# A change to a kernel

A Trainium2 kernel in raw Bass. Each change is traced through the code before it is run; then its result is given, and at the end why.

## The inputs

From the reference program:

~~~python
kernel_name = 'mk_flamingo_gated_d1_seqx_r8_7c6253'
~~~

The reference program's inputs, by name, type and shape:

~~~text
x: float32 [64, 64, 256]
ctx_2048: float32 [64, 64, 256]
pos_BxS2: int32 [64, 64]
itok_BxS_4096_4607: int32 [64, 64]
g_xattn: float32 [1]
g_ffn: float32 [1]
L0_xattn_Wq: float32 [2048, 256]
L0_xattn_Wk: float32 [512, 256]
L0_xattn_Wv: float32 [512, 256]
L0_xattn_Wo: float32 [256, 2048]
L0_xattn_q_norm_w: float32 [128]
L0_xattn_k_norm_w: float32 [128]
L0_ffn_w_router: float32 [256, 8]
L0_ffn_w_gate: float32 [8, 256, 176]
L0_ffn_w_up: float32 [8, 256, 176]
L0_ffn_w_down: float32 [8, 176, 256]
L0_ffn_ws_gate: float32 [256, 352]
L0_ffn_ws_up: float32 [256, 352]
L0_ffn_ws_down: float32 [352, 256]
~~~

## The kernel

This version passes the check below. Parts that the changes do not touch are left out, as marked.

~~~python
import concourse.bass as bass
from concourse import mybir
from contextlib import ExitStack
import numpy as np
F32 = mybir.dt.float32
F32R = mybir.dt.float32r
I32 = mybir.dt.int32
U32 = mybir.dt.uint32
BF16 = mybir.dt.bfloat16
ALU = mybir.AluOpType
ACT = mybir.ActivationFunctionType
AX = mybir.AxisListType
# ... lines 13 to 44 left out
def need(eng, sem, count):
    if not isinstance(count, int) or count > 0:
        eng.wait_ge(sem, count)
# ... lines 48 to 53 left out
def flamingo(nc, x, ctxT, posx, posc, invf, g_xattn, g_ffn, q_w, k_w, wq, wkv, wo, wr, wg, wd, out):
    ctx = ExitStack()
    with ctx:
# ... lines 57 to 95 left out
        assert stage_at[0] <= cursor[0] and EFC == 2 and REST <= AGAIN
        stage_end = cursor[0]
# ... lines 98 to 100 left out
        phase_end = cursor[0]
        wo_at = list(cursor)
        wo_s = parts("wo", [P, H, D])
        wo_end = cursor[0]
        turn_at = list(cursor)
# ... lines 106 to 110 left out
        turn_end = cursor[0]
        routed_at = list(cursor)
# ... lines 113 to 117 left out
        routed_end = cursor[0]
        ring_at = list(cursor)
        kv_in = [parts(f"kv_in{p}", [P, DC, 4, S]) for p in range(2)]
        ring_end = cursor[0]
        free_at = list(cursor)
# ... lines 123 to 131 left out
        early_at = list(cursor)
        qT = sb("qT", [P, NB, REP, S], F32)
        kT = sb("kT", [P, NB, P], F32)
        probs = sb("probs", [P, REP, P], F32)
        pT = sb("pT", [P, NB, REP * S], F32)
        aT = parts("aT", [P, REP, NB, S])
        early_end = cursor[0]
        row_max = sb("row_max", [P, REP], F32)
        neg_max = [sb(f"neg_max{p}", [P, REP], F32) for p in range(2)]
        row_sum = [sb(f"row_sum{p}", [P, REP], F32) for p in range(2)]
        row_inv = [sb(f"row_inv{p}", [P, REP], F32) for p in range(2)]
        late_at = list(cursor)
        free_end = cursor[0]
        CH = 8
        NCH = 2 * TILES // CH
        X0 = NCH // 2
        turn_p = sb("turn_p", [P, CH, HALF], F32, stage_at)
        pos_f = sb("pos_f", [P, 2 * TILES], F32, stage_at)
        sincos = [sb(f"sincos{c}", [P, CH, 2, HALF], F32,
                     early_at if c in (0, X0) else stage_at if c == 2 else None) for c in range(NCH)]
        invf_s = sb("invf_s", [P, HALF], F32, early_at)
        pos_i = sb("pos_i", [P, 2 * TILES], I32, early_at)
        assert early_at[0] <= early_end and cursor[0] <= nc.sbuf_usable_end, (early_at, early_end, cursor)
        wg_s = [sb("wg_hi", [P, DC, GU], F32R, phase_at), wg_lo]
        wd_s = [sb("wd_hi", [P, DN, D], F32R, phase_at), wd_lo]
        assert phase_at[0] <= phase_end and stage_at[0] <= stage_end, (phase_at, phase_end, stage_at, stage_end)
        y_n = [sb(f"y_n{p}", [P, D], F32, late_at) for p in range(2)]
        yT_both = [sb(f"yT{p}", [P, 2, DC, P], F32R, late_at) for p in range(2)]
        yT = [[yT_both[p][:, a, :, :] for a in (HI, LO)] for p in range(2)]
        below = sb("below", [P, P], F32R, late_at)
        ones = sb("ones", [P, P], F32R, late_at)
        below_f = sb("below_f", [P, P], F32, late_at)
        zeros = sb("zeros", [P, D], F32, late_at)
        logits = sb("logits", [P, E], F32, late_at)
        top_v = sb("top_v", [P, 8], F32, late_at)
        top_i = sb("top_i", [P, 8], U32, late_at)
        top_f = sb("top_f", [P, TOPK], F32, late_at)
        lead = sb("lead", [P, 1], F32, late_at)
        lead_t = sb("lead_t", [P, 1], F32, late_at)
        share = sb("share", [P, TOPK], F32, late_at)
        pick = sb("pick", [P, TOPK, E], F32, late_at)
        mask = sb("mask", [P, E], F32R, late_at)
        seen = sb("seen", [P, E], F32R, late_at)
        ranked = sb("ranked", [P, TOPK, E], F32, late_at)
        rank = sb("rank", [P, TOPK], F32, late_at)
        row_f = sb("row_f", [P, TOPK], F32, late_at)
        row_i = [sb(f"row_i{p}", [P, TOPK], I32, late_at) for p in range(2)]
        w_all = sb("w_all", [P, TILES, TOPK], F32, late_at)
        e_all = sb("e_all", [P, TILES, TOPK], F32, late_at)
        rank_all = sb("rank_all", [P, TILES, TOPK], F32, late_at)
        count = sb("count", [P, E], F32, late_at)
        first_pad = sb("first_pad", [P, E], I32, late_at)
        full = sb("full", [P, E], F32, late_at)
        upto = [sb(f"upto{n}", [P, E], F32, late_at) for n in range(4)]
        slot_no = sb("slot_no", [P, SLOTS], F32, late_at)
        s_expert, s_first, s_valid, s_row, s_a, s_b = [sb(n, [P, SLOTS], F32, late_at) for n in (
            "s_expert", "s_first", "s_valid", "s_row", "s_a", "s_b")]
        slot_expert = sb("slot_expert", [P, SLOTS], I32, late_at)
        slot_row = sb("slot_row", [P, SLOTS], I32, late_at)
        yS_both = [sb(f"yS{r}", [P, 2, DC, P], F32R, late_at if r < RING // 2 else ring_at) for r in range(RING)]
        yS = [[yS_both[r][:, a, :, :] for a in (HI, LO)] for r in range(RING)]
        assert late_at[0] <= nc.sbuf_usable_end and ring_at[0] <= ring_end, (late_at, ring_at, ring_end)
        past = sb("past", [P, SLOTS, E], F32, free_at)
        past_w = sb("past_w", [P, SLOTS, E], F32, free_at)
        at_e = sb("at_e", [P, TILES * TOPK, E], F32, free_at)
        at_w = sb("at_w", [P, TILES * TOPK, E], F32, free_at)
        at_s = sb("at_s", [P, TILES * TOPK], F32, free_at)
        at_f = sb("at_f", [P, TILES * TOPK], F32, free_at)
        at_all = sb("at_all", [P, TILES, TOPK], I32, free_at)
        s_in = [sb(f"s_in{p}", [P, D], F32, free_at) for p in range(2)]
        sT = [parts(f"sT{p}", [P, DC, P], free_at) for p in range(2)]
        s_silu = [sb(f"s_silu{p}", [P, F], F32, free_at) for p in range(2)]
        s_hid = [sb(f"s_hid{p}", [P, EFW], F32, free_at) for p in range(2)]
        s_hT = [parts(f"s_hT{p}", [P, EFC, P], free_at) for p in range(2)]
        s_out = [sb(f"s_out{p}", [P, D], F32, free_at) for p in range(2)]
        x1_all = sb("x1_all", [P, TILES, D], F32, wo_at)
        silu = [sb(f"silu{p}", [P, FS], F32, turn_at) for p in range(2)]
        hid = [sb(f"hid{p}", [P, FW], F32, turn_at) for p in range(2)]
        hT = parts("hT", [P, FC, P], turn_at)
        o_out = [sb(f"o_out{p}", [P, D], F32, turn_at) for p in range(2)]
        routed = [[sb(f"routed{r}{j}", [P, D], F32, routed_at) for j in range(TOPK)] for r in range(ROUTED_RING)]
        assert wo_at[0] <= wo_end and turn_at[0] <= turn_end and routed_at[0] <= routed_end, (
            wo_at, wo_end, turn_at, turn_end, routed_at, routed_end)
        assert free_at[0] <= free_end, (free_at, free_end)
        trig = nc.dram_tensor("trig_scratch", (2, TILES, P, 2, HALF), F32, kind="Internal").ap()
        x1_dram = nc.dram_tensor("x1_scratch", (TILES, P, D), F32, kind="Internal").ap()
        yT_dram = nc.dram_tensor("yT_scratch", (TILES, P, 2 * D), F32, kind="Internal").ap()
        xs_dram = nc.dram_tensor("xs_scratch", (E * STRIDE, D), F32, kind="Internal").ap()
        ys_dram = nc.dram_tensor("ys_scratch", (SLOTS * P, D), F32, kind="Internal").ap()
        def bank(name):
            return ctx.enter_context(nc.psum_tensor(name, [P, 512], F32))
        b_q, b_kv, b_qT, b_kT, b_sc, b_pT, b_aT, b_o = [
            bank(n) for n in ("b_q", "b_kv", "b_qT", "b_kT", "b_sc", "b_pT", "b_aT", "b_o")]
        b_count = b_pT
        b_sg, b_shT, b_sT, b_sy = [b_q, b_kv], [b_qT, b_kT], [b_sc, b_pT], [b_aT, b_o]
        b_early, b_late = (b_q, b_kv, b_qT, b_sc), (b_q, b_sc, b_pT, b_aT)
        def sem(name):
            return ctx.enter_context(nc.semaphore(name))
        ld_pos, ld_const, ld_wq, ld_wkv, ld_w2 = map(sem, ("ld_pos", "ld_const", "ld_wq", "ld_wkv", "ld_w2"))
        ld_wo = [sem(f"ld_wo{n}") for n in range(2)]
        ld_x, ld_ctx, ld_trig, ld_res, ld_slot = [[sem(f"{n}{p}") for p in range(2)] for n in (
            "ld_x", "ld_ctx", "ld_trig", "ld_res", "ld_slot")]
        ld_yS = [sem(f"ld_yS{r}") for r in range(RING // 2)]
        ld_routed = [sem(f"ld_routed{r}") for r in range(ROUTED_RING)]
        ld_x1 = [sem(f"ld_x1_{q}") for q in range(2)]
        ld_wr, st_yT, st_xs, st_pad = map(sem, ("ld_wr", "st_yT", "st_xs", "st_pad"))
        st_trig_first, st_trig = map(sem, ("st_trig_first", "st_trig"))
        st_x1, st_ys, st_out = [[sem(f"{n}{p}") for p in range(2)] for n in ("st_x1", "st_ys", "st_out")]
        consts_set, pos_ready, wsin_ready, sin_ready, gates_ready = map(sem, (
            "consts_set", "pos_ready", "wsin_ready", "sin_ready", "gates_ready"))
        step_v, angle_v, step_p, angle_p = map(sem, ("step_v", "angle_v", "step_p", "angle_p"))
        abs_ready = sem("abs_ready")
        w_hi, w_lo, wo_lo = map(sem, ("w_hi", "w_lo", "wo_lo"))
        q_done, kv_done, qT_done, kT_done, sc_done, pT_done, aT_done, o_done, xT_done = map(sem, (
            "q_done", "kv_done", "qT_done", "kT_done", "sc_done", "pT_done", "aT_done", "o_done", "xT_done"))
        q_sq, k_sq, q_out, exp_done, pT_out, aT_hi, x_hi, ctx_hi = map(sem, (
            "q_sq", "k_sq", "q_out", "exp_done", "pT_out", "aT_hi", "x_hi", "ctx_hi"))
        (v_out, k_out, k_turned, q_turned, max_found, max_ready, inv_ready, aT_lo, stats_done, ln_var,
         x_normed, x_lo, ctx_lo, x1_ready) = map(sem, (
             "v_out", "k_out", "k_turned", "q_turned", "max_found", "max_ready", "inv_ready", "aT_lo",
             "stats_done", "ln_var", "x_normed", "x_lo", "ctx_lo", "x1_ready"))
        p_normed, p_normed2, me_done, r_ready, q_summed, q_ready, k_ready, ve_done, rstd_ready, \
            cos_ready, sin_w_ready = map(sem, (
                "p_normed", "p_normed2", "me_done", "r_ready", "q_summed", "q_ready", "k_ready",
                "ve_done", "rstd_ready", "cos_ready", "sin_w_ready"))
        (wr_hi, wr_lo, below_set, below_cut, below_ready, stats2, var2, ve2_done, rstd2_ready, y_normed, yT_done, yT_hi,
         yT_lo, lg_done, lg_copied, top_found, lead_ready, idx_found, lead_done, top_copied, share_ready, pick_ready,
         w_ready, mask_ready, rk_done, rk_read, seen_ready, rank_ready, row_f_ready, row_ready) = map(sem, (
             "wr_hi", "wr_lo", "below_set", "below_cut", "below_ready", "stats2", "var2", "ve2_done", "rstd2_ready",
             "y_normed", "yT_done", "yT_hi", "yT_lo", "lg_done", "lg_copied", "top_found", "lead_ready", "idx_found",
             "lead_done", "top_copied", "share_ready", "pick_ready", "w_ready", "mask_ready", "rk_done", "rk_read",
             "seen_ready", "rank_ready", "row_f_ready", "row_ready"))
        (w2_hi, wg_lo_done, wd_lo_done, counts_done, early_read, table_step, tables_ready) = map(
            sem, ("w2_hi", "wg_lo_done", "wd_lo_done", "counts_done", "early_read", "table_step", "tables_ready"))
        sT_done, sT_hi, sT_lo, sg_done, s_silu_done, s_hid_ready, shT_done, shT_hi, shT_lo, sy_done, s_out_ready = map(
            sem, ("sT_done", "sT_hi", "sT_lo", "sg_done", "s_silu_done", "s_hid_ready", "shT_done", "shT_hi", "shT_lo",
                  "sy_done", "s_out_ready"))
        (gate_done, up_done, silu_done, pad_done, hid_ready, hT_done, hT_hi, hT_lo, y_done, shared_ready, mix_step,
         out_ready) = map(sem, (
             "gate_done", "up_done", "silu_done", "pad_done", "hid_ready", "hT_done", "hT_hi", "hT_lo", "y_done",
             "shared_ready", "mix_step", "out_ready"))
        SPLITS, WO_SPLITS = 4 + 2, 4
        N_CONST = 11
        block = ctx.enter_context(nc.Block())
        def split_pieces():
            for c in range(4):
                yield tuple(w[:, :, 512 * c:512 * c + 512] for w in (wq_raw, *wq_s)) + (ld_wq,)
                if c == 0:
                    for d in range(DC):
                        yield tuple(w[:, d, :, :] for w in (wkv_raw, *wkv_s)) + (ld_wkv,)
            for c in range(4):
                yield tuple(w[:, 4 * c:4 * c + 4, :] for w in (wo_raw, *wo_s)) + (ld_wo[c // 2],)
        QUERY_SPLITS = (1, 4, 5, 6)
        KV_SPLITS = 3
        WG_PIECES = [(c, o) for o in range(2 * FS, GU, 2 * FS) for c in range(DC)] + [(c, 0) for c in range(DC)]
        WD_PIECES = [(o, o + 2 * EFC) for o in range(FC, DN, 2 * EFC)] + [(0, FC)]
        SHARED_G, SHARED_D = (8, 9), 4
        W2_ORDER = [("g", n) for n in SHARED_G] + [("d", SHARED_D)] + [("g", n) for n in range(4)]
        for n in range(4):
            W2_ORDER += [("d", n)] + [("g", m) for m in range(4 + 2 * n, min(6 + 2 * n, 8))]
        first_late = [t for t in range(EARLY, TILES)]
        MIX_ORDER = [t for pair in zip(range(EARLY), first_late) for t in pair] + first_late[EARLY:]
        def banks(t):
            gate, up, hT_bank, y = b_early if t < EARLY else b_late
            return gate, up, hT_bank, b_o if 6 <= t < EARLY else y
        def mixes(t):
            def by(j):
# ... lines 299 to 307 left out
        def angle_steps(nce, chunks, spare, link, settle, done):
# ... lines 309 to 312 left out
            each(lambda c, a, turn: nce.tensor_tensor(
                a, pos_f[:, c * CH:(c + 1) * CH].unsqueeze(2).to_broadcast(shape),
                invf_s[:].unsqueeze(1).to_broadcast(shape), ALU.mult))
            each(lambda c, a, turn: nce.tensor_scalar(turn, a, 1 / (2 * np.pi), ROUND, ALU.mult, ALU.add))
            each(lambda c, a, turn: nce.tensor_scalar(turn, turn, 1.0, -ROUND, ALU.mult, ALU.add))
            for part in TWO_PI:
                if spare is None:
                    each(lambda c, a, turn: nce.scalar_tensor_tensor(out=a, in0=turn, scalar=-part, in1=a, op0=ALU.mult,
                                                                     op1=ALU.add))
                else:
                    each(lambda c, a, turn: nce.tensor_scalar(spare, turn, -part, 0.0, ALU.mult, ALU.add))
                    each(lambda c, a, turn: nce.tensor_tensor(a, a, spare, ALU.add))
# ... lines 325 to 332 left out
        def _(sp):
# ... lines 334 to 366 left out
            sp.dma_start(wo_raw[:, 0:H // 2, :], wo[:, 0:H // 2, :]).then_inc(ld_wo[0], 16)
# ... lines 368 to 396 left out
            sp.dma_start(wo_raw[:, H // 2:H, :], wo[:, H // 2:H, :]).then_inc(ld_wo[1], 16)
            def pair(i, first, last):
                for p in range(2):
# ... lines 400 to 408 left out
                    if isinstance(i, int) and i == 1:
# ... lines 410 to 422 left out
            sp.wait_ge(st_xs, 16 * TOPK * (TILES - PAD_TILES))
# ... lines 424 to 439 left out
            sp.wait_ge(st_xs, 16 * TOPK * TILES)
# ... lines 441 to 467 left out
        def _(pool):
            nc.gpsimd.memset(ident[:], 0.0).then_inc(consts_set, 1)
            nc.gpsimd.memset(minus_half[:], -0.5).then_inc(consts_set, 1)
            nc.gpsimd.memset(eps_rms[:], RMS_EPS).then_inc(consts_set, 1)
            nc.gpsimd.memset(eps_ln[:], LN_EPS).then_inc(consts_set, 1)
            nc.gpsimd.memset(half_pi[:], np.pi / 2).then_inc(consts_set, 1)
            nc.gpsimd.iota(expert_no[:], pattern=[[1, E]], base=0, channel_multiplier=0,
                           allow_small_or_imprecise_dtypes=True).then_inc(consts_set, 1)
            pool.wait_ge(consts_set, 6)
            nc.gpsimd.affine_select(out=ident[:], in_=ident[:], compare_op=ALU.not_equal, fill=1.0, base=0,
                                    pattern=[[-1, P]], channel_multiplier=1).then_inc(consts_set, 1)
            steps = [0]
            def link(ins, chunks):
                steps[0] += 1
                ins.then_inc(step_p, 1)
                pool.wait_ge(step_p, steps[0])
            def angles(c):
                angle_steps(nc.gpsimd, (c,), turn_p[:], link, None, angle_p)
            def cos_table(i, p):
                pool.wait_ge(ld_trig[p], 80 * (i + 1))
                nc.gpsimd.tensor_tensor(cos_w[p][:], trig_raw[p][:, :, 0:1, :].to_broadcast([P, 3, 2, HALF]), w_cos[:],
                                        ALU.mult).then_inc(cos_ready, 1)
            def sin_table(p):
                nc.gpsimd.tensor_tensor(sin_w[p][:], trig_raw[p][:, :, 1:2, :].to_broadcast([P, 3, 2, HALF]), w_sin[:],
                                        ALU.mult).then_inc(sin_w_ready, 1)
            def layer_rstd(t, p):
                need(pool, ln_var, t + 1)
                nc.gpsimd.tensor_tensor(ln_ve[:, p:p + 1], ln_mv[:, p, 1:2], eps_ln[:], ALU.add).then_inc(ve_done, 1)
                need(pool, ve_done, t + 1)
                nc.gpsimd.tensor_tensor(ln_rstd[:, p:p + 1], ln_ve[:, p:p + 1], minus_half[:, 0:1], ALU.pow) \
                  .then_inc(rstd_ready, 1)
            def scales(n, g):
                need(pool, q_sq, n + 1)
                need(pool, k_sq, n + 1)
                nc.gpsimd.tensor_tensor(qk_me[:], qk_ms[g % 2][:], eps_rms[:, 0:REP + NB], ALU.add).then_inc(me_done, 1)
                need(pool, me_done, n + 1)
                nc.gpsimd.tensor_tensor(qk_r[g % 2][:], qk_me[:], minus_half[:, 0:REP + NB], ALU.pow).then_inc(r_ready, 1)
            def query_sum(n, g):
                need(pool, q_turned, n + 1)
                nc.gpsimd.tensor_tensor(q_rot[g % 2][:], q_rot[g % 2][:], q_sin[g % 2][:], ALU.add) \
                  .then_inc(q_summed, 1)
                need(pool, q_summed, n + 1)
                nc.gpsimd.tensor_tensor(q_rot[g % 2][:], q_rot[g % 2][:],
                                        qk_r[g % 2][:, 0:REP].unsqueeze(2).to_broadcast([P, REP, HD]), ALU.mult) \
                  .then_inc(q_ready, 1)
            def key_sum(n, g):
                need(pool, k_turned, n + 1)
                nc.gpsimd.tensor_tensor(k_rot[g % 2][:], k_rot[g % 2][:], k_sin[g % 2][:], ALU.add) \
                  .then_inc(k_ready, 1)
            def layer_rstd2(t):
                need(pool, var2, t + 1)
                nc.gpsimd.tensor_tensor(ln2_ve[:], ln2_mv[:, 1:2], eps_ln[:], ALU.add).then_inc(ve2_done, 1)
                need(pool, ve2_done, t + 1)
                nc.gpsimd.tensor_tensor(ln2_rstd[:], ln2_ve[:], minus_half[:, 0:1], ALU.pow).then_inc(rstd2_ready, 1)
            def scatter(t, p, j):
                nc.gpsimd.indirect_dma_start(out=xs_dram[:, :],
                                             out_offset=bass.IndirectOffsetOnAxis(ap=row_i[p][:, j:j + 1], axis=0),
                                             in_=y_n[p][:], in_offset=None).then_inc(st_xs, 16)
            layer_rstd(0, 0)
            pool.wait_ge(pos_ready, 1)
            for c in CHUNKS_P[:2]:
                angles(c)
            pool.wait_ge(wsin_ready, 1)
            cos_table(0, 0)
            sin_table(0)
            def wo_lo_part(n):
                raw, hi, lo, loaded = list(split_pieces())[n]
                pool.wait_ge(w_hi, n + 1)
                nc.gpsimd.tensor_tensor(lo, raw, hi.bitcast(F32), ALU.subtract).then_inc(wo_lo, 1)
            wo_lo_part(SPLITS)
            scales(0, 0)
            query_sum(0, 0)
            wo_lo_part(SPLITS + 1)
            key_sum(0, 0)
            def pair(i, first, last):
                for u in range(2 * KVH):
                    p, g = divmod(u, KVH)
                    t, n = 2 * i + p, 8 * i + u
                    end = last and p == 1
                    if not (end and g == 3):
                        scales(n + 1, g + 1)
                        query_sum(n + 1, g + 1)
                        if g == 1 and not first:
                            need(pool, row_ready, t - 1)
                        if g == 2 and not first:
                            need(pool, st_xs, 32 * (t - 2) + 16)
                        if g == 3 and not first:
                            need(pool, st_xs, 32 * (t - 1))
                        key_sum(n + 1, g + 1)
                    if g in (1, 2) and not first:
                        scatter(t - 2, p, g - 1)
                    if g == 0 and not end:
                        cos_table(i + p, 1 - p)
                        layer_rstd(t + 1, 1 - p)
                    if g == 2 and not end:
                        sin_table(1 - p)
                    if g == 1 and not (first and p == 0):
                        layer_rstd2(t - 1)
                    if first and u == KVH:
                        pool.wait_ge(below_set, 1)
                        nc.gpsimd.affine_select(out=below_f[:], in_=below_f[:], compare_op=ALU.is_gt, fill=0.0, base=0,
                                                pattern=[[1, P]], channel_multiplier=-1).then_inc(below_cut, 1)
                        nc.gpsimd.iota(slot_no[:], pattern=[[1, SLOTS]], base=0, channel_multiplier=0,
                                       allow_small_or_imprecise_dtypes=True).then_inc(below_cut, 1)
            walk(pool, pair)
            def down_lo(n):
                pool.wait_ge(w2_hi, W2_ORDER.index(("d", n)) + 1)
                raw, hi, lo = w2_piece("d", n)
                nc.gpsimd.tensor_tensor(lo, raw, hi.bitcast(F32), ALU.subtract).then_inc(wd_lo_done, 1)
            down_lo(SHARED_D)
            pool.wait_ge(st_xs, 16 * TOPK * (TILES - 2))
            pool.wait_ge(st_pad, 16 * E)
            pool.wait_ge(row_ready, TILES - 1)
            scatter(TILES - 2, 0, 0)
            layer_rstd2(TILES - 1)
            pool.wait_ge(st_xs, 16 * (TOPK * (TILES - 2) + 1))
            scatter(TILES - 2, 0, 1)
            for n in range(2):
                down_lo(n)
            pool.wait_ge(st_xs, 16 * TOPK * (TILES - 1))
            pool.wait_ge(row_ready, TILES)
            scatter(TILES - 1, 1, 0)
            down_lo(2)
            pool.wait_ge(st_xs, 16 * (TOPK * (TILES - 1) + 1))
            scatter(TILES - 1, 1, 1)
            down_lo(3)
            pool.wait_ge(tables_ready, 3)
            for p in range(2):
                pool.wait_ge(st_ys[p], 16 * TURNS)
            def gather(m):
                r, t = m % ROUTED_RING, MIX_ORDER[m]
                if m >= ROUTED_RING:
                    pool.wait_ge(out_ready, m - ROUTED_RING + 1)
                for j in range(TOPK):
                    nc.gpsimd.indirect_dma_start(out=routed[r][j][:], out_offset=None, in_=ys_dram[:, :],
                                                 in_offset=bass.IndirectOffsetOnAxis(ap=at_all[:, t, j:j + 1], axis=0)) \
                      .then_inc(ld_routed[r], 16)
            for m in range(TILES):
                gather(m)
        @block.scalar
        def _(act):
            act.wait_ge(consts_set, 6)
            nc.scalar.activation(gates[:, 0:1], half_pi[:], ACT.Sin)
            turns = [0]
            def tables(c):
                if c in CHUNKS_V:
                    act.wait_ge(angle_v, CHUNKS_V.index(c) + 1)
                else:
                    act.wait_ge(angle_p, CHUNKS_P.index(c) + 1)
                turns[0] += 1
                cos, sin = sincos[c][:, :, 0, :], sincos[c][:, :, 1, :]
                nc.scalar.activation(cos, sin, ACT.Abs).then_inc(abs_ready, 1)
                nc.scalar.activation(sin, sin, ACT.Sin)
                act.wait_ge(abs_ready, turns[0])
                nc.scalar.activation(cos, cos, ACT.Sin, bias=half_pi[:], scale=-1.0).then_inc(sin_ready, 1)
                act.wait_ge(sin_ready, turns[0])
                src, t0 = divmod(c * CH, TILES)
                act.dma_start(trig[src, t0:t0 + CH, :, :, :].rearrange("t p c n -> p t (c n)"),
                              sincos[c][:].rearrange("p t c n -> p t (c n)")) \
                   .then_inc(st_trig_first if c in (0, X0) else st_trig, 16)
            pieces = list(split_pieces())
            def split_hi(some):
                for raw, hi, lo, loaded in some:
                    act.wait_ge(loaded, 16)
                    nc.scalar.activation(hi, raw, ACT.Copy).then_inc(w_hi, 1)
            def key_squares(n, g):
                need(act, kv_done, n + 1)
                kv = b_kv[:].rearrange("p (b w n) -> p b w n", b=NB, w=2)
                nc.scalar.activation(v_s[g % KVH][:], kv[:, :, 1, :], ACT.Copy).then_inc(v_out, 1)
                for b in range(NB):
                    last = nc.scalar.activation(junk[:, REP + b, :], kv[:, b, 0, :], ACT.Square, scale=HD ** -0.5,
# ... lines 639 to 795 left out
            def slot_out(m, i, p):
                if not isinstance(i, int) or i >= 1:
# ... lines 798 to 824 left out
        def _(dve):
# ... lines 826 to 838 left out
            def split_lo(some):
                for n, (raw, hi, lo, loaded) in some:
                    dve.wait_ge(w_hi, n + 1)
                    nc.vector.tensor_tensor(lo, raw, hi.bitcast(F32), ALU.subtract) \
                      .then_inc(w_lo if n < SPLITS else wo_lo, 1)
            def layer_stats(t, i, p):
                dve.wait_ge(ld_x[p], 16 * (i + 1))
                nc.vector.bn_stats(ln_stats[:], x_in[p][:]).then_inc(stats_done, 1)
            def layer_var(p):
                nc.vector.bn_aggr(ln_mv[:, p, :], ln_stats[:]).then_inc(ln_var, 1)
            def normalize_x(t, p):
                need(dve, rstd_ready, t + 1)
                nc.vector.tensor_scalar(x_n[:], x_in[p][:], ln_mv[:, p, 0:1], ln_rstd[:, p:p + 1], ALU.subtract,
                                        ALU.mult).then_inc(x_normed, 1)
            def context_lo(t, p):
                need(dve, ctx_hi, t + 1)
                nc.vector.tensor_tensor(kv_in[p][LO][:, :, 0::3, :], ctx_raw[p][:].rearrange("p c (b s) -> p c b s", b=NB),
                                        kv_in[p][HI][:, :, 0::3, :].bitcast(F32), ALU.subtract).then_inc(ctx_lo, 1)
            def normed_lo(t, p):
                need(dve, x_hi, t + 1)
                nc.vector.tensor_tensor(kv_in[p][LO][:, :, 1:3, :],
                                        b_kT[:, DC * P:2 * DC * P].rearrange("p (c b s) -> p c b s", c=DC, b=NB),
                                        kv_in[p][HI][:, :, 1:3, :].bitcast(F32), ALU.subtract).then_inc(x_lo, 1)
            def turn_keys(n, g, p):
                need(dve, r_ready, n + 1)
                kv = b_kv[:].rearrange("p (b w h n) -> p b w h n", b=NB, w=2, h=2)
                for b in range(NB):
                    r = qk_r[g % 2][:, REP + b:REP + b + 1]
                    k3 = "p (h n) -> p h n"
                    nc.vector.scalar_tensor_tensor(out=k_rot[g % 2][:, b, :].rearrange(k3, h=2), in0=kv[:, b, 0, :, :],
                                                   scalar=r, in1=cos_w[p][:, 1 + b, :, :], op0=ALU.mult, op1=ALU.mult)
                    last = nc.vector.scalar_tensor_tensor(out=k_sin[g % 2][:, b, :].rearrange(k3, h=2),
                                                          in0=kv[:, b, 0, ::-1, :], scalar=r,
                                                          in1=sin_w[p][:, 1 + b, :, :], op0=ALU.mult, op1=ALU.mult)
                last.then_inc(k_turned, 1)
            def turn_queries(n, g, t, p):
                need(dve, q_sq, n + 1)
                if g % KVH == 0:
                    need(dve, sin_w_ready, t + 1)
                q = b_q[:].rearrange("p (h a n) -> p h a n", h=REP, a=2)
                q4 = "p h (a n) -> p h a n"
                shape = [P, REP, 2, HALF]
                nc.vector.tensor_tensor(q_rot[g % 2][:].rearrange(q4, a=2), q,
                                        cos_w[p][:, 0, :, :].unsqueeze(1).to_broadcast(shape), ALU.mult)
                nc.vector.tensor_tensor(q_sin[g % 2][:].rearrange(q4, a=2), q[:, :, ::-1, :],
                                        sin_w[p][:, 0, :, :].unsqueeze(1).to_broadcast(shape), ALU.mult) \
                  .then_inc(q_turned, 1)
            def keys_out(n, g):
                need(dve, kT_done, n + 1)
                nc.vector.tensor_copy(kT[:].rearrange("p b n -> p (b n)"), b_kT[:, 0:NB * P]).then_inc(k_out, 1)
            def score_max(n, g):
                need(dve, sc_done, n + 1)
                nc.vector.tensor_reduce(row_max[:], b_sc[:].rearrange("p (j n) -> p j n", j=REP), AX.X, ALU.max) \
                  .then_inc(max_found, 1)
                need(dve, max_found, n + 1)
                nc.vector.tensor_scalar(neg_max[g % 2][:], row_max[:], -SCALE, None, ALU.mult).then_inc(max_ready, 1)
            def sum_inverse(n, g):
                need(dve, exp_done, n + 1)
                nc.vector.reciprocal(row_inv[g % 2][:], row_sum[g % 2][:]).then_inc(inv_ready, 1)
                need(dve, inv_ready, n + 1)
                nc.vector.tensor_tensor(probs[:, 1:REP, :], probs[:, 1:REP, :],
                                        row_inv[g % 2][:, 1:REP].unsqueeze(2).to_broadcast([P, REP - 1, P]),
                                        ALU.mult).then_inc(p_normed2, 1)
            def attended_lo(n, g):
                need(dve, aT_hi, n + 1)
                nc.vector.tensor_tensor(aT[LO][:].rearrange("p h b s -> p b h s"),
                                        b_aT[:].rearrange("p (b h s) -> p b h s", b=NB, h=REP),
                                        aT[HI][:].bitcast(F32).rearrange("p h b s -> p b h s"), ALU.subtract) \
                  .then_inc(aT_lo, 1)
            def residual(t, i, p):
                if not isinstance(i, int) or i >= 1:
                    dve.wait_ge(st_x1[p], 16 * i)
                dve.wait_ge(ld_res[p], 16 * (i + 1))
                need(dve, o_done, KVH * (t + 1))
                nc.vector.scalar_tensor_tensor(out=x1_out[p][:], in0=b_o[:, 0:D], scalar=gates[:, 0:1],
                                               in1=x_res[p][:], op0=ALU.mult, op1=ALU.add).then_inc(x1_ready, 1)
            def layer_stats2(t, p):
                need(dve, x1_ready, t + 1)
                nc.vector.bn_stats(ln2_stats[:], x1_out[p][:]).then_inc(stats2, 1)
            def layer_var2():
                nc.vector.bn_aggr(ln2_mv[:], ln2_stats[:]).then_inc(var2, 1)
            def normalize_y(t, p):
                need(dve, rstd2_ready, t + 1)
                nc.vector.tensor_scalar(y_n[p][:], x1_out[p][:], ln2_mv[:, 0:1], ln2_rstd[:], ALU.subtract,
                                        ALU.mult).then_inc(y_normed, 1)
            def tokens_lo(t, p):
                need(dve, yT_hi, t + 1)
                nc.vector.tensor_tensor(yT[p][LO][:].rearrange("p c n -> p (c n)"), b_kT[:, D:2 * D],
                                        yT[p][HI][:].rearrange("p c n -> p (c n)").bitcast(F32), ALU.subtract) \
                  .then_inc(yT_lo, 1)
            def copy_logits(t):
                need(dve, lg_done, t + 1)
                nc.vector.tensor_reduce(logits[:], b_kT[:, D:D + 2 * E].rearrange("p (a e) -> p e a", a=2), AX.X,
                                        ALU.add).then_inc(lg_copied, 1)
            def top_two(t):
                nc.vector.max(top_v[:], logits[:]).then_inc(top_found, 1)
                need(dve, top_found, t + 1)
                nc.vector.tensor_tensor(lead[:], top_v[:, 0:1], top_v[:, 1:2], ALU.subtract).then_inc(lead_ready, 1)
                nc.vector.max_index(top_i[:], top_v[:], logits[:]).then_inc(idx_found, 1)
            def of_tile(a, t):
                return a[:, bass.ds(t, 1), :].rearrange("p a j -> p (a j)")
            def weights_and_mask(t):
                need(dve, idx_found, t + 1)
                nc.vector.tensor_copy(top_f[:], top_i[:, 0:TOPK]).then_inc(top_copied, 1)
                nc.vector.tensor_copy(of_tile(e_all, t), top_i[:, 0:TOPK])
                need(dve, lead_done, t + 1)
                nc.vector.tensor_scalar(share[:, 0:1], lead_t[:], ROUTED_SCALE / 2, ROUTED_SCALE / 2, ALU.mult, ALU.add)
                nc.vector.tensor_scalar(share[:, 1:2], lead_t[:], -ROUTED_SCALE / 2, ROUTED_SCALE / 2, ALU.mult,
                                        ALU.add).then_inc(share_ready, 1)
                need(dve, top_copied, t + 1)
                for n in range(TOPK):
                    last = nc.vector.tensor_scalar(pick[:, n, :], expert_no[:], top_f[:, n:n + 1], None, ALU.is_equal)
                last.then_inc(pick_ready, 1)
                need(dve, share_ready, t + 1)
                nc.vector.tensor_scalar(of_tile(w_all, t), share[:], gates[:, 1:2], None, ALU.mult).then_inc(w_ready, 1)
                need(dve, pick_ready, t + 1)
                nc.vector.tensor_tensor(mask[:], pick[:, 0, :], pick[:, 1, :], ALU.add).then_inc(mask_ready, 1)
            def rows_of_tokens(t, p):
                need(dve, rk_read, t + 1)
                nc.vector.tensor_reduce(rank[:], ranked[:], AX.X, ALU.add).then_inc(rank_ready, 1)
                need(dve, rank_ready, t + 1)
                nc.vector.scalar_tensor_tensor(out=row_f[:], in0=top_f[:], scalar=float(STRIDE), in1=rank[:], op0=ALU.mult,
                                               op1=ALU.add).then_inc(row_f_ready, 1)
                nc.vector.tensor_copy(of_tile(rank_all, t), rank[:])
                need(dve, row_f_ready, t + 1)
                nc.vector.tensor_copy(row_i[p][:], row_f[:]).then_inc(row_ready, 1)
            def read_ranks(t):
                need(dve, rk_done, t + 1)
                nc.vector.tensor_tensor(ranked[:], pick[:], b_kT[:, D:D + E].unsqueeze(1).to_broadcast([P, TOPK, E]),
                                        ALU.mult).then_inc(rk_read, 1)
                nc.vector.tensor_tensor(seen[:], seen[:].bitcast(F32), mask[:].bitcast(F32), ALU.add) \
                  .then_inc(seen_ready, 1)
            pieces2 = iter([name for name in W2_ORDER if name[0] == "g"])
            def split2_lo(count):
                for name in [next(pieces2) for _ in range(count)]:
                    raw, hi, lo = w2_piece(*name)
                    dve.wait_ge(w2_hi, W2_ORDER.index(name) + 1)
                    nc.vector.tensor_tensor(lo, raw, hi.bitcast(F32), ALU.subtract).then_inc(wg_lo_done, 1)
            layer_stats(0, 0, 0)
            dve.wait_ge(stats_done, 1)
            layer_var(0)
            normalize_x(0, 0)
            angles(0, X0)
            split_lo(pieces[0:1])
            context_lo(0, 0)
            angles(1, X0 + 1)
            split_lo(pieces[1:3])
            normed_lo(0, 0)
            split_lo(pieces[3:4])
            dve.wait_ge(ld_const, 16 * N_CONST)
            nc.vector.tensor_scalar(w_sin[:, :, 0, :], w_sin[:, :, 0, :], -1.0, None, ALU.mult).then_inc(wsin_ready, 1)
            split_lo(pieces[4:6])
            layer_stats(1, 0, 1)
            dve.wait_ge(stats_done, 2)
            layer_var(1)
            turn_queries(0, 0, 0, 0)
            angles(3, X0 + 3)
            turn_keys(0, 0, 0)
            split_lo(pieces[8:9])
            def hidden(t):
                dve.wait_ge(silu_done, t + 1)
                dve.wait_ge(up_done, t + 1)
                need(dve, hT_done, t - 1)
                nc.vector.tensor_tensor(hid[t % 2][:, 0:FS], silu[t % 2][:], banks(t)[1][:, 0:FS], ALU.mult) \
                  .then_inc(hid_ready, 1)
            def hidden_lo(t):
# ... lines 1005 to 1013 left out
            def first_sum(m):
# ... lines 1015 to 1017 left out
                nc.vector.scalar_tensor_tensor(out=x1_all[:, t, :], in0=routed[r][0][:], scalar=w_all[:, t, 0:1],
                                               in1=x1_all[:, t, :], op0=ALU.mult, op1=ALU.add).then_inc(mix_step, 1)
            def second_sum(m):
# ... lines 1021 to 1023 left out
                nc.vector.scalar_tensor_tensor(out=o_out[m % 2][:], in0=routed[r][1][:], scalar=w_all[:, t, 1:2],
# ... lines 1025 to 1245 left out
        def _(pe):
# ... lines 1247 to 1377 left out
            def router(t, p):
                if isinstance(t, int) and t == 0:
# ... lines 1380 to 1549 left out
def kernel(x, ctx_2048, pos_BxS2, itok_BxS_4096_4607, g_xattn, g_ffn, L0_xattn_Wq, L0_xattn_Wk, L0_xattn_Wv,
# ... lines 1551 to 1568 left out
    ins = {
# ... lines 1570 to 1578 left out
        "wo": arr(L0_xattn_Wo).T.reshape(H, P, D).transpose(1, 0, 2),
# ... lines 1580 to 1592 left out
~~~

## The check

Each version is built for the chip and then run in the instruction-level simulator with its race detector on. The run must end, and the outputs must be finite and agree with the reference within bounds. A version can fail by a data race, a semaphore race, a deadlock, NaN or inf, wrong values, a read of memory that it has not written, or a refusal by the build. The simulator fills memory that was never written with NaN and refuses most reads of bytes that still belong to an earlier tile.

## Change 1, to the kernel above

~~~diff
--- before.py
+++ after.py
@@ -549,10 +549,6 @@
                         query_sum(n + 1, g + 1)
                         if g == 1 and not first:
                             need(pool, row_ready, t - 1)
-                        if g == 2 and not first:
-                            need(pool, st_xs, 32 * (t - 2) + 16)
-                        if g == 3 and not first:
-                            need(pool, st_xs, 32 * (t - 1))
                         key_sum(n + 1, g + 1)
                     if g in (1, 2) and not first:
                         scatter(t - 2, p, g - 1)
@@ -919,6 +915,8 @@
                 nc.vector.bn_aggr(ln2_mv[:], ln2_stats[:]).then_inc(var2, 1)
             def normalize_y(t, p):
                 need(dve, rstd2_ready, t + 1)
+                if not isinstance(t, int) or t >= 2:
+                    dve.wait_ge(st_xs, 32 * (t - 1))
                 nc.vector.tensor_scalar(y_n[p][:], x1_out[p][:], ln2_mv[:, 0:1], ln2_rstd[:], ALU.subtract,
                                         ALU.mult).then_inc(y_normed, 1)
             def tokens_lo(t, p):
~~~

### Trace

1. Hunk 1 (Pool `pair`) removes two `need(pool, st_xs, ...)`: `32 * (t - 2) + 16` at g == 2 and `32 * (t - 1)` at g == 3. Hunk 2 (Vector `normalize_y`) adds `dve.wait_ge(st_xs, 32 * (t - 1))` for t >= 2, or whenever t is not an int. Touched: semaphore `st_xs`, and through it `y_n[p]`, `row_i[p]` and `xs_dram`. There is no new buffer, operand or space.

2. What did the removed waits order? `scatter(t - 2, p, g - 1)` runs at g == 1 (j=0) and g == 2 (j=1), after that unit's waits. Each scatter adds 16.
 - t=2: j=0 of tile 0 is issued at g=1. The old wait at g=2 was 32*0+16 = 16, so j=0 had landed before j=1 was issued. The old wait at g=3 was 32.
 - t=3: the waits were 48 and 64.
 - General t: the count before j=0 was 32*(t-2).

 At most one scatter was ever in flight.

3. Does the new wait protect `y_n[p]`? `normalize_y(t, p)` writes `y_n[p]`, last read by the scatters of tile t-2. Through tile t-2 the total is 32*(t-1), which matches the literal: t=2 gives 32, t=3 gives 64. `rows_of_tokens(t, p)` rewrites `row_i[p]` and needs the router of t, so it follows the normalisation of t. The arithmetic is right if only tiles up to t-2 have contributed.

4. Can it hang? Tile t-2 is scattered during Pool's unit loop of tile t. `layer_rstd2(t - 1)` at g == 1 of tile t serves tile t-1, so `normalize_y(t)` follows Pool's g == 1 of tile t+1. By then both scatters of t-2 have been issued in Pool order. No cycle shows in the printed lines. The call site of `normalize_y` is left out, but its `need(dve, rstd2_ready, t + 1)` fixes this.

5. Can other increments meet the new wait? At g == 1 of tile t+1, Pool runs `scatter(t - 1, p, 0)` and only then `layer_rstd2(t)`. Take t=2: `scatter(1, 1, 0)` is issued before rstd2 of tile 2, so before the wait for 32. The possible increments are 16 (tile 0, j=0), 16 (tile 0, j=1) and 16 (tile 1, j=0). Nothing on Pool now waits for tile 0 first; `need(pool, row_ready, ...)` concerns index production only. So 32 can be met with tile 0's j=1 unfinished while its `y_n[0]` is still being read. The Trainium skill's DMA page warns of this: two DMAs in flight on one semaphore can fill a count before the earlier one has landed. This is a real fault, repeated for each later tile.

6. What about the two scatters against each other? Both have `out=xs_dram[:, :]` with indices from `row_i`, and both now run unordered. t=2: j=0 at g=1, then j=1 at g=2, with only `scales`, `query_sum` and `key_sum` between; none waits for `st_xs`. The DMA page states that two DMAs through the same engine are not ordered; only the completion semaphore orders them. Do the writes overlap? The indices are expert*STRIDE + rank, distinct in value, but the declared destination of each is the whole `xs_dram`. An access check that goes by the access pattern sees two unordered writes to the same DRAM tensor.

7. Is that reading supported by the kernel? In the tail, `pool.wait_ge(st_xs, 16 * (TOPK * (TILES - 2) + 1))` stands between `scatter(TILES - 2, 0, 0)` and `scatter(TILES - 2, 0, 1)`. It protects neither `y_n` nor `row_i`, which both scatters only read. Its only effect is to order the two writes to `xs_dram`, and the removed g == 2 wait did the same inside the loop.

8. Remaining places. The tail's first wait, `16 * TOPK * (TILES - 2)`, is the whole total issued by then, so it is exact. The `sp` wait on `TILES - PAD_TILES` depends on a constant in left-out lines. `wait_ge` with a loop-valued count is already used in `need`, so the added operand is legal.

9. Weighing: two faults come from the same removal. The unordered writes of tile 0's scatters to `xs_dram` occur at t=2, g=2. The ambiguous `st_xs` wait comes later, on Vector for tile 2 during Pool's tile 3. If destinations are judged by their declared access pattern, the data race is met first; if by actual rows, the semaphore race is what remains. The forecast is a data race, with a semaphore race as the close alternative.

Verdict before the run: it fails with a data race (chance of passing: 7 in 100).

### Result

The version failed with a semaphore race.

~~~text
SemaphoreRace: DVE (I-3335) waits for semaphore $129 st_xs >= 32, which can be met by Pool (I-1158) (incremented it to 16), Pool (I-1178) (incremented it to 32) and also by Pool (I-1178) (incremented it to 32), Pool (I-1234) (incremented it to 48): on hardware the wait may pass after either.
~~~

## Trying a fix

Step 5 found it: I-1158 and I-1178 are tile 0's scatters, I-1234 is `scatter(1, 1, 0)`, and I-3335 is the added `normalize_y` wait. Removing the g == 3 wait let I-1234 replace I-1158. A repair must order each tile's first scatter behind the counted pair.

~~~diff
--- before.py
+++ after.py
@@ -550,4 +550,6 @@
                         if g == 1 and not first:
                             need(pool, row_ready, t - 1)
+                        if g == 3 and not first:
+                            need(pool, st_xs, 32 * (t - 1))
                         key_sum(n + 1, g + 1)
                     if g in (1, 2) and not first:
~~~

At g == 3 of tile t, Pool has issued exactly 32 * (t - 1), so `scatter(t - 1, ...)` follows every increment that `normalize_y(t)` counts. The tail's own first wait covers the last two tiles. The g == 2 wait stays removed and the Vector wait stays. The remaining risk is a hidden data race between the two scatters of one tile into `xs_dram`; their rows differ, and no data race was reported before this message. Chance of passing: 73 in 100.

The patched version passed the check.

The pass confirms the cure: in the loop the g == 3 wait puts each tile's pair ahead of the next tile's first scatter. The two scatters of one tile stay free to overlap there. Vector's wait now adds no order, since `layer_rstd2(t)` follows Pool's wait, so what remains of the change is the removal of the g == 2 wait. The forecast's "must" is too strong: ordering that scatter after Vector's wait would also meet the rule. The forecast's "covers the last two tiles" is false: for `normalize_y` the tail's first wait covers only tile TILES - 1. The patched version was not run on a chip.

## Why change 1 failed

An increment that a wait does not count is safe when it is ordered after the wait, or after the increments that the wait counted. `scatter(1, 1, 0)` had neither order; before the change the g == 3 wait gave the second, and through `rstd2_ready` it protected `y_n`.

On a chip `y_n[0]` could be overwritten while a scatter of tile 0 still reads it (not run).

The trace in hindsight. Step 5 reached the reported fault with the right three increments. Its "repeated for each later tile" is false for the last tile: there the tail's `pool.wait_ge(st_xs, 16 * TOPK * (TILES - 2))` stands before the next scatter, so the count is exact.

Step 9 then ranked it below the claim of step 6, that the whole-tensor `out=xs_dram[:, :]` makes the two scatters a data race. The patched version leaves the two scatters of a tile in the loop without a wait between them, and it passed, so the check raises no such race there. So step 9's "two faults come from the same removal" is false: the fault comes from the removal of the g == 3 wait alone. Step 6 itself found the indices distinct. Its list of what lies between the two scatters also misses `layer_rstd2(t - 1)`, which does not wait for `st_xs` either.

Step 7 supported the claim with "Its only effect is to order the two writes to `xs_dram`". This says too much: the wait also orders the two scatters' increments of `st_xs`. Step 7 also passed over the g == 3 wait, the one that puts 32 before `scatter(1, 1, 0)`; the run shows that the g == 2 wait is not needed for the check.

To carry over. When waits between increments of one semaphore are moved or removed, list for each remaining wait every increment that can land before it passes; if more are possible than its count needs, and the extra ones are not ordered after the counted ones, the wait no longer tells which increments met it.
